# A change to a kernel

A Trainium2 kernel in Tile for eight cores. Each change is traced through the code before it is run; then its result is given, and at the end why.

## The reference

~~~python
import numpy as np
import jax
import jax.numpy as jnp
def _softmax(x, axis=-1):
    return jax.nn.softmax(x, axis=axis)
def _gelu(x):
    return jax.nn.gelu(x, approximate=True)
def _silu(x):
    return jax.nn.silu(x)
def _sigmoid(x):
    return jax.nn.sigmoid(x)
def _layernorm(x, axis=-1, eps=1e-05):
    m = jnp.mean(x, axis=axis, keepdims=True)
    v = jnp.var(x, axis=axis, keepdims=True)
    return (x - m) / jnp.sqrt(v + eps)
def _scatter_add(tgt, idx, src, axis=0):
    return tgt.at[idx].add(src)
def _segment_sum(src, seg, n):
    return jax.ops.segment_sum(src, seg, n)
kernel_name = 'mk_seq_preln_d1_jaxref_r8_dd4255'
def setup_float32(seed: int=0):
    np.random.seed(seed)
    _w = jnp.asarray
    def _L0_attn_setup():
        import jax, jax.numpy as jnp
        import numpy as np
        import math
        B_SZ, T, D_IN, D_OUT, N = (8, 512, 128, 128, 64)
        RMIN, RMAX, MAX_PHASE = (0.9, 1.0, 6.283)
        key = jax.random.key(0)
        ks = jax.random.split(key, 9)
        x = jax.random.normal(ks[0], (B_SZ, T, D_IN), dtype=jnp.float32)
        u1 = jax.random.uniform(ks[1], (N,), dtype=jnp.float32)
        u2 = jax.random.uniform(ks[2], (N,), dtype=jnp.float32)
        nu_log = jnp.log(-0.5 * jnp.log(u1 * (RMAX + RMIN) * (RMAX - RMIN) + RMIN ** 2))
        theta_log = jnp.log(MAX_PHASE * u2)
        lam_mod = jnp.exp(-jnp.exp(nu_log))
        gamma_log = jnp.log(jnp.sqrt(1.0 - jnp.square(lam_mod)))
        B_re = jax.random.normal(ks[3], (N, D_IN), dtype=jnp.float32) / math.sqrt(2 * D_IN)
        B_im = jax.random.normal(ks[4], (N, D_IN), dtype=jnp.float32) / math.sqrt(2 * D_IN)
        C_re = jax.random.normal(ks[5], (D_OUT, N), dtype=jnp.float32) / math.sqrt(N)
        C_im = jax.random.normal(ks[6], (D_OUT, N), dtype=jnp.float32) / math.sqrt(N)
        D = jax.random.normal(ks[7], (D_OUT, D_IN), dtype=jnp.float32) / math.sqrt(D_IN)
        return {'x': x, 'nu_log': nu_log, 'theta_log': theta_log, 'gamma_log': gamma_log, 'B_re': B_re, 'B_im': B_im, 'C_re': C_re, 'C_im': C_im, 'D': D}
    _L0_attn_in = _L0_attn_setup()
    def _L0_ffn_setup():
        import jax, jax.numpy as jnp
        import numpy as np
        B, T, C = (2, 64, 128)
        I = 512
        E = 8
        K = 2
        key = jax.random.key(0)
        ks = jax.random.split(key, 8)
        s = 0.02
        return {'x': jax.random.normal(ks[0], (B, T, C), jnp.float32), 'Wr1': jax.random.normal(ks[1], (C, C // 4), jnp.float32) * s, 'br1': jnp.zeros((C // 4,), jnp.float32), 'Wr2': jax.random.normal(ks[2], (C // 4, E), jnp.float32) * s, 'br2': jnp.zeros((E,), jnp.float32), 'Ws1': jax.random.normal(ks[3], (C, I), jnp.float32) * s, 'bs1': jnp.zeros((I,), jnp.float32), 'Ws2': jax.random.normal(ks[4], (I, C), jnp.float32) * s, 'bs2': jnp.zeros((C,), jnp.float32), 'We1': jax.random.normal(ks[5], (E, C, I), jnp.float32) * s, 'be1': jnp.zeros((E, I), jnp.float32), 'We2': jax.random.normal(ks[6], (E, I, C), jnp.float32) * s, 'be2': jnp.zeros((E, C), jnp.float32)}
    _L0_ffn_in = _L0_ffn_setup()
    _d = {'L0_attn_x': _L0_attn_in['x'], 'L0_attn_nu_log': _L0_attn_in['nu_log'], 'L0_attn_theta_log': _L0_attn_in['theta_log'], 'L0_attn_gamma_log': _L0_attn_in['gamma_log'], 'L0_attn_B_re': _L0_attn_in['B_re'], 'L0_attn_B_im': _L0_attn_in['B_im'], 'L0_attn_C_re': _L0_attn_in['C_re'], 'L0_attn_C_im': _L0_attn_in['C_im'], 'L0_attn_D': _L0_attn_in['D'], 'L0_ffn_Wr1': _L0_ffn_in['Wr1'], 'L0_ffn_br1': _L0_ffn_in['br1'], 'L0_ffn_Wr2': _L0_ffn_in['Wr2'], 'L0_ffn_br2': _L0_ffn_in['br2'], 'L0_ffn_Ws1': _L0_ffn_in['Ws1'], 'L0_ffn_bs1': _L0_ffn_in['bs1'], 'L0_ffn_Ws2': _L0_ffn_in['Ws2'], 'L0_ffn_bs2': _L0_ffn_in['bs2'], 'L0_ffn_We1': _L0_ffn_in['We1'], 'L0_ffn_be1': _L0_ffn_in['be1'], 'L0_ffn_We2': _L0_ffn_in['We2'], 'L0_ffn_be2': _L0_ffn_in['be2']}
    _x0 = _d['L0_attn_x']
    _d['L0_attn_x'] = jax.random.normal(jax.random.fold_in(jax.random.key(0), 1), (2, 1024, 128), dtype=_x0.dtype)
    del _x0
    return _d
def reference_float32(L0_attn_x, L0_attn_nu_log, L0_attn_theta_log, L0_attn_gamma_log, L0_attn_B_re, L0_attn_B_im, L0_attn_C_re, L0_attn_C_im, L0_attn_D, L0_ffn_Wr1, L0_ffn_br1, L0_ffn_Wr2, L0_ffn_br2, L0_ffn_Ws1, L0_ffn_bs1, L0_ffn_Ws2, L0_ffn_bs2, L0_ffn_We1, L0_ffn_be1, L0_ffn_We2, L0_ffn_be2):
    def _L0_attn_ref(x, nu_log, theta_log, gamma_log, B_re, B_im, C_re, C_im, D):
        import jax, jax.numpy as jnp
        import numpy as np
        import math
        B_SZ, T, D_IN, D_OUT, N = (8, 512, 128, 128, 64)
        RMIN, RMAX, MAX_PHASE = (0.9, 1.0, 6.283)
        lam = jnp.exp(-jnp.exp(nu_log) + 1j * jnp.exp(theta_log))
        gamma = jnp.exp(gamma_log)
        Bmat = B_re + 1j * B_im
        Bu = jnp.einsum('bti,ni->btn', x.astype(Bmat.dtype), Bmat) * gamma
        A = jnp.broadcast_to(lam, Bu.shape)
        def combine(e1, e2):
            a1, b1 = e1
            a2, b2 = e2
            return (a1 * a2, a2 * b1 + b2)
        _, states = jax.lax.associative_scan(combine, (A, Bu), axis=1)
        Cmat = C_re + 1j * C_im
        y = jnp.einsum('btn,on->bto', states, Cmat).real + jnp.einsum('bti,oi->bto', x, D)
        return y
    def _L0_ffn_ref(x, Wr1, br1, Wr2, br2, Ws1, bs1, Ws2, bs2, We1, be1, We2, be2):
        import jax, jax.numpy as jnp
        import numpy as np
        B, T, C = (2, 64, 128)
        I = 512
        E = 8
        K = 2
        Bb, Tt, Cc = x.shape
        xf = x.reshape(-1, Cc)
        logits = jax.nn.relu(xf @ Wr1 + br1) @ Wr2 + br2
        gates = jax.nn.softmax(logits, axis=-1)
        tg, ti = jax.lax.top_k(gates, K)
        tg = jax.nn.softmax(tg / K, axis=-1)
        out = jax.nn.silu(xf @ Ws1 + bs1) @ Ws2 + bs2
        for e in range(E):
            h = jax.nn.silu(xf @ We1[e] + be1[e]) @ We2[e] + be2[e]
            w = jnp.sum(tg * (ti == e), axis=-1)
            out = out + w[:, None] * h
        return out.reshape(Bb, Tt, Cc)
    x = L0_attn_x
    x = x + _L0_attn_ref(_layernorm(x, axis=-1), L0_attn_nu_log, L0_attn_theta_log, L0_attn_gamma_log, L0_attn_B_re, L0_attn_B_im, L0_attn_C_re, L0_attn_C_im, L0_attn_D)
    x = x + _L0_ffn_ref(_layernorm(x, axis=-1), L0_ffn_Wr1, L0_ffn_br1, L0_ffn_Wr2, L0_ffn_br2, L0_ffn_Ws1, L0_ffn_bs1, L0_ffn_Ws2, L0_ffn_bs2, L0_ffn_We1, L0_ffn_be1, L0_ffn_We2, L0_ffn_be2)
    return x
_drawn_inputs = setup_float32
def setup_float32(seed=0):
    import zlib
    import numpy as np
    out = dict(_drawn_inputs(seed))
    spreads = {'L0_ffn_br1': (0.0, 0.666),
     'L0_ffn_br2': (0.0, 0.1),
     'L0_ffn_bs1': (0.0, 0.566),
     'L0_ffn_bs2': (0.0, 0.1),
     'L0_ffn_be1': (0.0, 0.8),
     'L0_ffn_be2': (0.0, 0.1)}
    factors = {'L0_ffn_Wr1': 3.188}
    for name, (base, spread) in spreads.items():
        noise = np.random.default_rng([zlib.crc32(name.encode()), seed]).standard_normal(out[name].shape)
        drawn = base * np.exp(spread * noise) if base else spread * noise
        out[name] = jnp.asarray(drawn.astype(out[name].dtype))
    for name, factor in factors.items():
        out[name] = (out[name] * factor).astype(out[name].dtype)
    return out
def setup_inputs():
    return {k: jnp.asarray(v).astype(jnp.bfloat16) for k, v in setup_float32(0).items()}
def reference(**inputs):
    out = reference_float32(**{k: v.astype(jnp.float32) for k, v in inputs.items()})
    return jax.tree.map(lambda v: v.astype(jnp.bfloat16), out)
~~~

## The kernel

This version passes the check below.

~~~python
import math
import concourse.bass as bass
import concourse.tile as tile
from concourse import mybir
from concourse.libnrt import (
    PhysicalAddress,
    get_dma_mask_from_physical,
    logical_to_physical_core_id,
)
F32 = mybir.dt.float32
BF16 = mybir.dt.bfloat16
I32 = mybir.dt.int32
U32 = mybir.dt.uint32
AF = mybir.ActivationFunctionType
OP = mybir.AluOpType
ET = mybir.EngineType
N_ARMS = 512
CHUNK = 256
LN_EPS = 1e-5
def input_shard_spec():
    return {"L0_attn_x": ("core_a", ("core_b", "hbm"), None)}
def _phys(arm, rank):
    base = arm.logical - arm.logical % 8
    node = int(arm) // 128
    lg = base + rank
    return logical_to_physical_core_id(lg % 128, node & 1, trn_type="TRN2")
def _route(arm, rank):
    dst = PhysicalAddress.from_phys(_phys(arm, rank))
    mask = get_dma_mask_from_physical(arm.pa.phys % 128, dst.phys)
    return dst, mask
def _lowest(mask, n):
    out = 0
    for e in range(16):
        if mask >> e & 1 and n:
            out |= 1 << e
            n -= 1
    return out
def kernel(tc: tile.TileContext, ins: dict, outs: list) -> None:
    nc = tc.nc
    I = {k.replace("L0_attn_", "").replace("L0_ffn_", "f_"): v for k, v in ins.items()}
    out = outs[0]
    sb = tc.sbuf_pool(name="sb", bufs=1)
    ps = tc.psum_pool(name="ps", bufs=1)
    with sb as pool, ps as pp, nc.allow_low_precision(reason="bf16 activations"), \
            nc.allow_non_contiguous_dma(reason="small params"):
        _body(tc, nc, I, out, pool, pp)
def _body(tc, nc, I, out, pool, pp):
    groups = [list(range(8))]
    recv = pool.tile([128, 8, 2, 128], BF16, name="recv")
    gin = pool.tile([128, 3], BF16, name="gin")
    order = {ET.PE, ET.Activation, ET.DVE, ET.Pool, ET.SP}
    with tc.manual_schedule(engines=order):
        _work(tc, nc, I, out, pool, pp, recv, gin, groups)
def _work(tc, nc, I, out, pool, pp, recv, gin, groups):
    V, S, G, T, SP = nc.vector, nc.scalar, nc.gpsimd, nc.tensor, nc.sync
    E = 9
    def sbt(shape, dt, name):
        return pool.tile(shape, dt, name=name)
    def pst(shape, dt, tag):
        return pp.tile(shape, dt, name=tag, tag=tag, bufs={"A": 4, "B": 3, "D": 1}[tag])
    def spin(n):
        t = pst([128, 128], F32, "D")
        for _ in range(n):
            T.matmul(t[:], dz[:], dz[:], start=True, stop=True)
    lam = sbt([128, 3], BF16, "lam")
    x_sb = sbt([128, 2, 128], BF16, "x_sb")
    bcat = sbt([128, 128], BF16, "bcat")
    ccat = sbt([128, 128], BF16, "ccat")
    d_sb = sbt([128, 128], BF16, "d_sb")
    w1 = sbt([128, E, 512], BF16, "w1")
    w1t = sbt([128, E, 512], BF16, "w1t")
    w2 = sbt([128, E, 4, 128], BF16, "w2")
    wr1 = sbt([128, 32], BF16, "wr1")
    wr1t = sbt([128, 32], BF16, "wr1t")
    wr2 = sbt([33, 8], BF16, "wr2")
    b2 = sbt([E, 128], BF16, "b2")
    def dup(v):
        a = v[:]
        return bass.AP(a.tensor, a.offset, [[0, 2], [1, 64], [1, 1]])
    def row(v):
        return v[:].rearrange("(o i) -> o i", o=1)
    G.dma_start(out=bcat[64:128, :], in_=I["B_im"][:, :])
    SP.dma_start(out=x_sb[:], in_=I["x"][0].rearrange("(h p) f -> p h f", p=128))
    SP.dma_start(out=lam[:, 0:1], in_=dup(I["theta_log"]))
    SP.dma_start(out=bcat[0:64, :], in_=I["B_re"][:, :])
    SP.dma_start(out=lam[:, 1:2], in_=dup(I["nu_log"]))
    SP.dma_start(out=lam[:, 2:3], in_=dup(I["gamma_log"]))
    sched1 = (1, 2, 3, 0, 4, 5, 6, 7, 8)
    def load_w1(e, n=1):
        if e:
            SP.dma_start(out=w1[:, e:e + n, :], in_=I["f_We1"][e - 1:e - 1 + n].rearrange("e c i -> c e i"))
        else:
            SP.dma_start(out=w1[:, 0, :], in_=I["f_Ws1"][:, :])
    def load_w2(e, n=1):
        if e:
            SP.dma_start(out=w2[:, e:e + n],
                         in_=I["f_We2"][e - 1:e - 1 + n].rearrange("e (p b) c -> p e b c", b=4))
        else:
            SP.dma_start(out=w2[:, 0], in_=I["f_Ws2"].rearrange("(p b) c -> p b c", b=4))
    load_w1(1, 2)
    SP.dma_start(out=ccat[:, 0:64], in_=I["C_re"][:, :])
    SP.dma_start(out=ccat[:, 64:128], in_=I["C_im"][:, :])
    SP.dma_start(out=d_sb[:], in_=I["D"][:, :])
    load_w1(3, 2)
    load_w1(0)
    SP.dma_start(out=wr1[:], in_=I["f_Wr1"][:, :])
    SP.dma_start(out=wr1t[127:128, :], in_=row(I["f_br1"]))
    SP.dma_start(out=w1t[127:128, 1:9, :], in_=I["f_be1"][:, :].rearrange("(o e) i -> o e i", o=1))
    SP.dma_start(out=w1t[127:128, 0, :], in_=row(I["f_bs1"]))
    SP.dma_start(out=wr2[0:32, :], in_=I["f_Wr2"][:, :])
    SP.dma_start(out=wr2[32:33, :], in_=row(I["f_br2"]))
    load_w1(5, 2)
    load_w1(7, 2)
    load_w2(1, 2)
    load_w2(3, 2)
    load_w2(0)
    load_w2(5, 2)
    load_w2(7, 2)
    iq = sbt([128, 256], BF16, "iq")
    ident = iq[:, 0:128]
    proj = sbt([128, 128], BF16, "proj")
    cst = sbt([128, 8], F32, "cst")
    sg = sbt([128, 2], F32, "sg")
    zx = sbt([128, 256], BF16, "zx")
    r1 = sbt([33, 256], BF16, "r1")
    wgt = sbt([128, 2, 9], BF16, "wgt")
    stat = sbt([128, 2, 9], F32, "stat")
    stat2 = sbt([128, 2, 9], F32, "stat2")
    warm = sbt([128, 1], F32, "warm")
    dz = sbt([128, 128], BF16, "dz")
    V.memset(dz[:], 0.0)
    V.memset(cst[:, 0:1], math.pi / 2)
    S.activation(warm[:], cst[:, 0:1], AF.Silu)
    V.memset(iq[:], 0.0)
    V.memset(cst[:, 1:2], math.e)
    V.memset(cst[:, 2:3], math.exp(-1.0))
    V.memset(cst[:, 3:5], -0.5)
    V.memset(cst[:, 5:6], 256.0)
    V.memset(cst[:, 6:7], 0.0)
    V.memset(sg[:], -1.0)
    V.memset(sg[0:64, 0:1], 1.0)
    for st in (stat, stat2):
        V.memset(st[:, :, 6:9], 0.0)
        V.memset(st[:, :, 8:9], 128 * LN_EPS)
    V.memset(proj[:], 0.0)
    V.memset(gin[:], 0.0)
    V.memset(wgt[:], 1.0)
    V.memset(zx[:], 1.0)
    V.memset(r1[32:33, :], 1.0)
    def fill(dst, ncol, base, val):
        G.affine_select(out=dst, in_=dst, pattern=[[-1, ncol]], compare_op=OP.not_equal,
                        fill=val, base=base, channel_multiplier=1)
    tpos = sbt([128, 256], F32, "tpos")
    for arm in tc.SwitchCoreId([ET.Pool], n=N_ARMS):
        G.iota(tpos[:], pattern=[[1, 256]], base=CHUNK * (arm.logical % 4), channel_multiplier=0,
               allow_small_or_imprecise_dtypes=True)
    fill(ident, 128, 0, 1.0)
    fill(iq[:, 128:192], 64, -64, 1.0)
    fill(iq[:, 192:256], 64, 0, -1.0)
    fill(proj[:], 128, 0, 1.0)
    G.affine_select(out=proj[:], in_=proj[:], pattern=[[0, 128]], compare_op=OP.not_equal,
                    fill=-1.0, base=-127, channel_multiplier=1)
    tsc = sbt([128, 256], F32, "tsc")
    V.tensor_scalar(out=tsc[:], in0=tpos[:], scalar1=1.0 / (2 * math.pi), scalar2=None, op0=OP.mult)
    spin(32)
    par = sbt([128, 8], F32, "par")
    mv1 = sbt([128, 2, 2], F32, "mv1")
    rstd = sbt([128, 2], F32, "rstd")
    kint = sbt([128, 256], I32, "kint")
    frac = sbt([128, 2, 256], F32, "frac")
    cs = sbt([128, 2, 256], BF16, "cs")
    G.tensor_tensor(out=par[:, 0:1], in0=cst[:, 1:2], in1=lam[:, 0:1], op=OP.pow)
    for j in range(2):
        V.bn_stats(out=stat[:, j, 0:6], in_=x_sb[:, j])
    for j in range(2):
        V.bn_aggr(out=mv1[:, j], in_=stat[:, j])
    G.tensor_tensor(out=rstd[:], in0=mv1[:, :, 1], in1=cst[:, 3:5], op=OP.pow)
    xc = sbt([128, 2, 128], BF16, "xc")
    for j in range(2):
        V.tensor_scalar(out=xc[:, j], in0=x_sb[:, j], scalar1=mv1[:, j, 0:1], scalar2=None, op0=OP.subtract)
    V.tensor_scalar(out=kint[:], in0=tsc[:], scalar1=par[:, 0:1], scalar2=None, op0=OP.mult)
    V.scalar_tensor_tensor(out=frac[:, 1], in0=tsc[:], scalar=par[:, 0:1], in1=kint[:],
                           op0=OP.mult, op1=OP.subtract)
    G.tensor_tensor(out=par[:, 1:2], in0=cst[:, 1:2], in1=lam[:, 1:2], op=OP.pow)
    wT = pst([128, 256], F32, "B")
    T.matmul(wT[:], bcat[:], iq[:], start=True, stop=True)
    bu = sbt([128, 2, 128], BF16, "bu")
    G.tensor_tensor(out=par[:, 3:4], in0=cst[:, 2:3], in1=par[:, 1:2], op=OP.pow)
    xh = sbt([128, 2, 128], BF16, "xh")
    xT_ps = pst([128, 2, 128], BF16, "B")
    xT = sbt([128, 256], BF16, "xT")
    spin(2)
    S.copy(bu[:].rearrange("p k n -> p (k n)"), wT[:])
    for j in range(2):
        V.tensor_scalar(out=xh[:, j], in0=xc[:, j], scalar1=rstd[:, j:j + 1], scalar2=None, op0=OP.mult)
        T.transpose(xT_ps[:, j], xh[:, j], ident)
    S.activation(cs[:, 1], frac[:, 1], AF.Sin, scale=2 * math.pi)
    S.activation(frac[:, 0], frac[:, 1], AF.Abs)
    V.tensor_copy(out=xT[:], in_=xT_ps[:].rearrange("p h t -> p (h t)"))
    S.activation(cs[:, 0], frac[:, 0], AF.Sin, scale=-2 * math.pi, bias=cst[:, 0:1])
    uv = pst([128, 2, 256], F32, "A")
    spin(3)
    for k in (1, 0):
        T.matmul(uv[:, k], bu[:, k], xT[:], start=True, stop=True)
    enter = tc.collective(replica_groups=groups, shared_outs=[gin[:]], sems=1, alternate_barrier_sems=True)
    cc = enter.__enter__()
    G.tensor_tensor(out=par[:, 2:3], in0=cst[:, 1:2], in1=lam[:, 2:3], op=OP.pow)
    gam = sbt([128, 2], F32, "gam")
    G.tensor_tensor(out=gam[:], in0=sg[:], in1=par[:, 2:3].to_broadcast([128, 2]), op=OP.mult)
    G.tensor_tensor(out=par[:, 4:5], in0=par[:, 3:4], in1=cst[:, 5:6], op=OP.pow)
    iota8 = sbt([128, 2, 8], F32, "iota8")
    G.iota(iota8[:], pattern=[[0, 2], [1, 8]], base=0, channel_multiplier=0,
           allow_small_or_imprecise_dtypes=True)
    rf = sbt([128, 128], F32, "rf")
    rpow = sbt([128, 256], BF16, "rpow")
    V.tensor_tensor_scan(out=rf[:, 0:32], data0=par[:, 3:4].to_broadcast([128, 32]),
                         data1=cst[:, 6:7].to_broadcast([128, 32]),
                         initial=1.0, op0=OP.mult, op1=OP.add)
    for n in (32, 64):
        S.activation(rf[:, n:2 * n], rf[:, 0:n], AF.Copy, scale=rf[:, n - 1:n])
    S.copy(rpow[:, 0:128], rf[:])
    S.activation(rpow[:, 128:256], rf[:], AF.Copy, scale=rf[:, 127:128])
    csr = sbt([128, 2, 256], BF16, "csr")
    rot = sbt([128, 2, 256], BF16, "rot")
    for k in (1, 0):
        V.tensor_tensor(out=rot[:, k], in0=uv[:, k], in1=cs[:, k], op=OP.mult)
    win = sbt([128, 256], BF16, "win")
    V.tensor_tensor(out=win[:], in0=rot[:, 0], in1=rot[:, 1], op=OP.add)
    gs = sbt([128, 256], BF16, "gs")
    V.tensor_tensor_scan(out=gs[:], data0=par[:, 3:4].to_broadcast([128, 256]), data1=win[:],
                         initial=0.0, op0=OP.mult, op1=OP.add)
    for arm in tc.SwitchCoreId([ET.Pool], n=N_ARMS):
        rank = arm.logical % 8
        q = rank % 4
        if q == 3:
            cc.wait_entry_barrier(synchronizes=[gin[:]])
        for d in range(1, 4 - q):
            dst, mask = _route(arm, rank + d)
            cc.remote_dma(gin[:, 3 - d:4 - d], gs[:, 255:256], remote_sem=cc.sems[0],
                          pid=dst.pnc, routing_id=dst.rid, dma_engine_mask=_lowest(mask, 2))
        if q:
            cc.wait_inc(cc.sems[0], 2 * q, acquire=[gin[:]])
    enter.__exit__(None, None, None)
    def fold_mm(e):
        wp = pst([128, 512], F32, "A")
        T.matmul(wp[:], proj[:], w1[:, e], start=True, stop=True)
        return wp
    def fold(e, eng):
        wp = fold_mm(e)
        if eng is S:
            S.copy(w1t[0:127, e], wp[0:127])
        else:
            V.tensor_copy(out=w1t[0:127, e], in_=wp[0:127])
    cT = pst([128, 2, 128], BF16, "B")
    T.transpose(cT[:, 0], ccat[:], ident)
    T.transpose(cT[0:64, 1], ccat[:, 64:128], ident)
    T.transpose(cT[64:128, 1], ccat[:, 0:64], ident)
    dTp = pst([128, 128], BF16, "B")
    T.transpose(dTp[:], d_sb[:], ident)
    kc = sbt([128, 2, 128], BF16, "kc")
    for k in range(2):
        S.activation(kc[:, k], cT[:, k], AF.Copy, scale=gam[:, k:k + 1])
    dT = sbt([128, 128], BF16, "dT")
    S.copy(dT[:], dTp[:])
    fold(1, S)
    fold(2, S)
    fold(3, S)
    fold(4, S)
    spin(4)
    ypt = [pst([128, 128], F32, "B") for _ in range(2)]
    yp = [t[:] for t in ypt]
    pcs = sbt([128, 2, 256], BF16, "pcs")
    for k in range(2):
        V.tensor_tensor(out=pcs[:, k], in0=cs[:, k], in1=gs[:], op=OP.mult)
    for k in range(2):
        V.tensor_tensor(out=csr[:, k], in0=cs[:, k], in1=rpow[:], op=OP.mult)
    def toks(t, h):
        return t[:, h * 128:(h + 1) * 128]
    for j, y in enumerate(yp):
        T.matmul(y, ident, x_sb[:, j], start=True, stop=False)
        T.matmul(y, toks(xT[:], j), dT[:], start=False, stop=False)
        T.matmul(y, toks(pcs[:, 0], j), kc[:, 0], start=False, stop=False)
        T.matmul(y, toks(pcs[:, 1], j), kc[:, 1], start=False, stop=False)
    wr2h = sbt([33, 8], BF16, "wr2h")
    wrp = pst([128, 32], F32, "B")
    T.matmul(wrp[:], proj[:], wr1[:], start=True, stop=True)
    S.copy(wr1t[0:127, :], wrp[0:127, :])
    spin(6)
    g0 = sbt([128, 3], F32, "g0")
    V.tensor_tensor_scan(out=g0[:], data0=par[:, 4:5].to_broadcast([128, 3]), data1=gin[:],
                         initial=0.0, op0=OP.mult, op1=OP.add)
    kg = sbt([128, 2, 128], BF16, "kg")
    for k in range(2):
        V.tensor_scalar(out=kg[:, k], in0=kc[:, k], scalar1=g0[:, 2:3], scalar2=None, op0=OP.mult)
        for j, y in enumerate(yp):
            T.matmul(y, toks(csr[:, k], j), kg[:, k], start=False, stop=(k == 1))
    mv2 = sbt([128, 2, 2], F32, "mv2")
    rs2 = sbt([128, 2], F32, "rs2")
    yc = sbt([128, 2, 128], BF16, "yc")
    xn = sbt([128, 2, 128], BF16, "xn")
    acc = sbt([128, 2, 128], F32, "acc")
    for h in range(2):
        V.bn_stats(out=stat2[:, h, 0:6], in_=yp[h])
    for h in range(2):
        V.bn_aggr(out=mv2[:, h], in_=stat2[:, h])
    G.tensor_tensor(out=rs2[:], in0=mv2[:, :, 1], in1=cst[:, 3:5], op=OP.pow)
    G.dma_start(out=b2[0:8, :], in_=I["f_be2"][:, :])
    G.dma_start(out=b2[8:9, :], in_=row(I["f_bs2"]))
    ya = pst([128, 2, 128], F32, "B")
    for h in range(2):
        for a in range(2):
            o = ya[64 * a:64 * a + 64, h]
            pick = slice(128 * h + a, 128 * h + 128, 2)
            T.matmul(o, ident[:, a::2], x_sb[:, h], start=True, stop=False)
            T.matmul(o, xT[:, pick], dT[:], start=False, stop=False)
            for k in range(2):
                T.matmul(o, pcs[:, k, pick], kc[:, k], start=False, stop=False)
            for k in range(2):
                T.matmul(o, csr[:, k, pick], kg[:, k], start=False, stop=(k == 1))
    fold(0, S)
    fold(5, S)
    f6 = fold_mm(6)
    for h in range(2):
        V.tensor_scalar(out=yc[:, h], in0=yp[h], scalar1=mv2[:, h, 0:1], scalar2=None, op0=OP.subtract)
    V.tensor_scalar(out=wr2h[:], in0=wr2[:], scalar1=0.5, scalar2=None, op0=OP.mult)
    zp = [pst([128, 128], F32, t) for t in "DB"]
    perm = ident.rearrange("p (m a) -> p a m", a=2)
    V.tensor_scalar(out=xn[:, 0], in0=yc[:, 0], scalar1=rs2[:, 0:1], scalar2=None, op0=OP.mult)
    V.tensor_scalar(out=xn[:, 1], in0=yc[:, 1], scalar1=rs2[:, 1:2], scalar2=None, op0=OP.mult)
    for h in range(2):
        T.matmul(zp[h][:].rearrange("p (a m) -> p a m", a=2), xn[:, h], perm, start=True, stop=True)
    f7 = fold_mm(7)
    f8 = fold_mm(8)
    V.tensor_copy(out=zx[0:127, 0:128], in_=zp[0][0:127, :])
    S.copy(zx[0:127, 128:256], zp[1][0:127, :])
    S.copy(w1t[0:127, 6], f6[0:127])
    V.tensor_copy(out=w1t[0:127, 7], in_=f7[0:127])
    hss, hsh = {}, {}
    def up_mm(e, g):
        hp = pst([128, 2, 256], F32, "A")
        for k in range(2):
            T.matmul(hp[:, k], w1t[:, e, 2 * g + k::4], zx[:], start=True, stop=True)
        return hp
    def up(e, g):
        up_act(e, g, up_mm(e, g))
    def up_act(e, g, hp):
        hs = pool.tile([128, 2, 256], BF16, name="hs", tag="hs", bufs=12)
        S.activation(hs[:], hp[:], AF.Silu)
        hss[e, g] = hs
    def up_half(e, h):
        hp = pst([128, 4, 128], F32, "A")
        for b in range(4):
            T.matmul(hp[:, b], w1t[:, e, b::4], toks(zx[:], h), start=True, stop=True)
        hs = pool.tile([128, 4, 128], BF16, name="hs", tag="hs", bufs=12)
        S.activation(hs[:], hp[:], AF.Silu)
        hsh[e, h] = hs
    def down(e, h, o):
        for b in range(4):
            if (e, h) in hsh:
                hs = hsh[e, h][:, b]
            else:
                hs = toks(hss[e, b // 2][:, b % 2], h)
            T.matmul(o, hs, w2[:, e, b], start=(b == 0), stop=(b == 3 and e > 0))
    def down_half(e, h, tag):
        o = pst([128, 128], F32, tag)
        down(e, h, o[:])
        combine(e, h, o[:])
    w = sbt([128, 2, 8], F32, "w")
    res = [sbt([128, 128], BF16, f"res{h}") for h in range(2)]
    def combine(e, h, o):
        V.scalar_tensor_tensor(out=acc[:, h] if e < 8 else res[h][:], in0=o,
                               scalar=w[:, h, e - 1:e], in1=acc[:, h],
                               op0=OP.mult, op1=OP.add)
    rp = pst([32, 256], F32, "D")
    T.matmul(rp[:], wr1t[:], zx[:], start=True, stop=True)
    V.tensor_scalar(out=r1[0:32, :], in0=rp[:], scalar1=0.0, scalar2=None, op0=OP.max)
    V.tensor_copy(out=w1t[0:127, 8], in_=f8[0:127])
    V.tensor_copy(out=acc[:], in_=ya[:])
    up(1, 0)
    up(1, 1)
    u20 = up_mm(2, 0)
    lp = pst([128, 2, 8], F32, "D")
    for h in range(2):
        T.matmul(lp[:, h], r1[:, h * 128:(h + 1) * 128], wr2h[:], start=True, stop=True)
    rt = sbt([128, 2, 48], F32, "rt")
    m8, th, rc, eq0, eq1, sc = (rt[:, :, 8 * k:8 * k + 8] for k in range(6))
    idx = sbt([128, 2, 8], U32, "idx")
    idf = sbt([128, 2, 8], F32, "idf")
    wab = sbt([128, 2, 2, 8], F32, "wab")
    for h in range(2):
        V.max(out=m8[:, h], in_=lp[:, h])
    V.tensor_tensor(out=th, in0=m8[:, :, 0:1].to_broadcast([128, 2, 8]), in1=m8, op=OP.subtract)
    S.activation(th, th, AF.Tanh)
    up_act(2, 0, u20)
    for h in range(2):
        V.max_index(out=idx[:, h], in_max=m8[:, h], in_values=lp[:, h])
    V.tensor_copy(out=idf[:, :, 0:2], in_=idx[:, :, 0:2])
    for k, eq in enumerate((eq0, eq1)):
        V.tensor_tensor(out=eq, in0=iota8[:], in1=idf[:, :, k:k + 1].to_broadcast([128, 2, 8]),
                        op=OP.is_equal)
    V.tensor_scalar(out=th, in0=th, scalar1=1.0, scalar2=None, op0=OP.add)
    V.tensor_scalar(out=eq0, in0=eq0, scalar1=0.5, scalar2=None, op0=OP.mult)
    V.reciprocal(out=rc, in_=th)
    V.scalar_tensor_tensor(out=wab[:, 0], in0=eq1, scalar=0.5, in1=eq0, op0=OP.mult, op1=OP.add)
    V.tensor_reduce(out=sc[:, :, 0:1], in_=rc, axis=mybir.AxisListType.X, op=OP.add)
    V.scalar_tensor_tensor(out=wab[:, 1], in0=eq1, scalar=-0.5, in1=eq0, op0=OP.mult, op1=OP.add)
    V.tensor_scalar(out=sc[:, :, 1:2], in0=sc[:, :, 0:1], scalar1=-4.0, scalar2=16.0, op0=OP.mult, op1=OP.add)
    V.reciprocal(out=sc[:, :, 2:3], in_=sc[:, :, 1:2])
    V.scalar_tensor_tensor(out=sc[:, :, 3:4], in0=rc[:, :, 1:2], scalar=1.0, in1=sc[:, :, 2:3],
                           op0=OP.subtract, op1=OP.mult)
    obank = {}
    def down2(e):
        obank[e] = pst([128, 2, 128], F32, "B")
        for h in range(2):
            down(e, h, obank[e][:, h])
    def combine2(e):
        for h in range(2):
            combine(e, h, obank[e][:, h])
    up(2, 1)
    up(3, 0)
    up(3, 1)
    S.activation(sc[:, :, 4:5], sc[:, :, 3:4], AF.Tanh)
    for h in range(2):
        V.scalar_tensor_tensor(out=w[:, h], in0=wab[:, 1, h], scalar=sc[:, h, 4:5], in1=wab[:, 0, h],
                               op0=OP.mult, op1=OP.add)
    V.tensor_copy(out=wgt[:, :, 0:8], in_=w[:])
    down2(1)
    up(0, 0)
    up(0, 1)
    down2(2)
    combine2(1)
    up(4, 0)
    up(4, 1)
    down2(3)
    combine2(2)
    up(5, 0)
    up(5, 1)
    wts = sbt([9, 2, 128], BF16, "wts")
    wtp = pst([9, 2, 128], BF16, "D")
    for h in range(2):
        T.transpose(wtp[:, h], wgt[:, h, :], ident)
    V.tensor_copy(out=wts[:], in_=wtp[:])
    combine2(3)
    down2(4)
    combine2(4)
    up_half(6, 0)
    up_half(7, 0)
    o0 = pst([128, 2, 128], F32, "D")
    for h in range(2):
        down(0, h, o0[:, h])
        T.matmul(o0[:, h], wts[:, h], b2[:], start=False, stop=True)
    V.tensor_tensor(out=acc[:], in0=acc[:], in1=o0[:], op=OP.add)
    up_half(8, 0)
    up_half(6, 1)
    down_half(5, 0, "B")
    down_half(6, 0, "B")
    up_half(7, 1)
    down_half(5, 1, "B")
    down_half(7, 0, "B")
    up_half(8, 1)
    down_half(6, 1, "B")
    down_half(8, 0, "A")
    down_half(7, 1, "B")
    down_half(8, 1, "A")
    for h in range(1):
        G.memset(recv[:].rearrange("m r a c -> m (r a c)").bitcast(F32), 0.0)
    pieces = ((0, 0, 8), (1, 0, 6), (1, 6, 8))
    with tc.collective(replica_groups=groups, shared_outs=[recv[:]], sems=3, alternate_barrier_sems=True) as cc:
        for arm in tc.SwitchCoreId([ET.Pool], n=N_ARMS):
            if arm.logical % 8 == 0:
                for p, (h, lo, hi) in enumerate(pieces):
                    cc.wait_inc(cc.sems[p], (hi - lo) * 16, acquire=[recv[64 * h:64 * h + 64, lo:hi]])
        rows = out.rearrange("b (q h m a) c -> h m (b q) (a c)", q=4, h=2, a=2)
        for h, lo, hi in pieces:
            SP.dma_start(
                out=rows[h, :, lo:hi],
                in_=recv[64 * h:64 * h + 64, lo:hi].rearrange("m r a c -> m r (a c)"),
            )
        for arm in tc.SwitchCoreId([ET.Pool], n=N_ARMS):
            rank = arm.logical % 8
            dst, mask = _route(arm, 0)
            for p, (h, lo, hi) in enumerate(pieces):
                if lo <= rank < hi:
                    for a in range(2):
                        cc.remote_dma(recv[64 * h:64 * h + 64, rank, a, :], res[h][64 * a:64 * a + 64, :],
                                      remote_sem=cc.sems[p], pid=dst.pnc, routing_id=dst.rid,
                                      dma_engine_mask=_lowest(mask, 8))
~~~

## The check

Each version is built for the chip and then run in the instruction-level simulator with its race detector on. The run must end, and the outputs must be finite and agree with the reference within bounds. A version can fail by a data race, a semaphore race, a deadlock, NaN or inf, wrong values, a read of memory that it has not written, or a refusal by the build. The simulator fills memory that was never written with NaN and refuses most reads of bytes that still belong to an earlier tile. Tile gives a tile its slot at its first write; tiles of one tag take their slots in the order in which the code first writes them, while other ready work may be reordered; a deadlock over slots is found when the kernel is built.

## Change 1, to the kernel above

~~~diff
--- before.py
+++ after.py
@@ -71,14 +71,16 @@
     w1t = sbt([128, E, 512], BF16, "w1t")
     w2 = sbt([128, E, 4, 128], BF16, "w2")
     wr1 = sbt([128, 32], BF16, "wr1")
-    wr1t = sbt([128, 32], BF16, "wr1t")
-    wr2 = sbt([33, 8], BF16, "wr2")
-    b2 = sbt([E, 128], BF16, "b2")
+    wr1t = sbt([128, 128], BF16, "wr1t")
+    wr2 = sbt([128, 8], BF16, "wr2")
+    b2 = sbt([128, 128], BF16, "b2")
     def dup(v):
         a = v[:]
         return bass.AP(a.tensor, a.offset, [[0, 2], [1, 64], [1, 1]])
     def row(v):
         return v[:].rearrange("(o i) -> o i", o=1)
+    V.memset(wr1t[:], 0.0)
+    V.memset(wr2[:], 0.0)
     G.dma_start(out=bcat[64:128, :], in_=I["B_im"][:, :])
     SP.dma_start(out=x_sb[:], in_=I["x"][0].rearrange("(h p) f -> p h f", p=128))
     SP.dma_start(out=lam[:, 0:1], in_=dup(I["theta_log"]))
@@ -104,7 +106,7 @@
     load_w1(3, 2)
     load_w1(0)
     SP.dma_start(out=wr1[:], in_=I["f_Wr1"][:, :])
-    SP.dma_start(out=wr1t[127:128, :], in_=row(I["f_br1"]))
+    SP.dma_start(out=wr1t[127:128, 0:32], in_=row(I["f_br1"]))
     SP.dma_start(out=w1t[127:128, 1:9, :], in_=I["f_be1"][:, :].rearrange("(o e) i -> o e i", o=1))
     SP.dma_start(out=w1t[127:128, 0, :], in_=row(I["f_bs1"]))
     SP.dma_start(out=wr2[0:32, :], in_=I["f_Wr2"][:, :])
@@ -122,8 +124,8 @@
     cst = sbt([128, 8], F32, "cst")
     sg = sbt([128, 2], F32, "sg")
     zx = sbt([128, 256], BF16, "zx")
-    r1 = sbt([33, 256], BF16, "r1")
-    wgt = sbt([128, 2, 9], BF16, "wgt")
+    r1 = sbt([128, 256], BF16, "r1")
+    wgt = sbt([128, 2, 128], BF16, "wgt")
     stat = sbt([128, 2, 9], F32, "stat")
     stat2 = sbt([128, 2, 9], F32, "stat2")
     warm = sbt([128, 1], F32, "warm")
@@ -144,8 +146,11 @@
         V.memset(st[:, :, 8:9], 128 * LN_EPS)
     V.memset(proj[:], 0.0)
     V.memset(gin[:], 0.0)
-    V.memset(wgt[:], 1.0)
+    V.memset(b2[:], 0.0)
+    V.memset(wgt[:], 0.0)
+    V.memset(wgt[:, :, 8:9], 1.0)
     V.memset(zx[:], 1.0)
+    V.memset(r1[:], 0.0)
     V.memset(r1[32:33, :], 1.0)
     def fill(dst, ncol, base, val):
         G.affine_select(out=dst, in_=dst, pattern=[[-1, ncol]], compare_op=OP.not_equal,
@@ -281,10 +286,10 @@
         T.matmul(y, toks(xT[:], j), dT[:], start=False, stop=False)
         T.matmul(y, toks(pcs[:, 0], j), kc[:, 0], start=False, stop=False)
         T.matmul(y, toks(pcs[:, 1], j), kc[:, 1], start=False, stop=False)
-    wr2h = sbt([33, 8], BF16, "wr2h")
+    wr2h = sbt([128, 8], BF16, "wr2h")
     wrp = pst([128, 32], F32, "B")
     T.matmul(wrp[:], proj[:], wr1[:], start=True, stop=True)
-    S.copy(wr1t[0:127, :], wrp[0:127, :])
+    S.copy(wr1t[0:127, 0:32], wrp[0:127, :])
     spin(6)
     g0 = sbt([128, 3], F32, "g0")
     V.tensor_tensor_scan(out=g0[:], data0=par[:, 4:5].to_broadcast([128, 3]), data1=gin[:],
@@ -371,9 +376,9 @@
         V.scalar_tensor_tensor(out=acc[:, h] if e < 8 else res[h][:], in0=o,
                                scalar=w[:, h, e - 1:e], in1=acc[:, h],
                                op0=OP.mult, op1=OP.add)
-    rp = pst([32, 256], F32, "D")
+    rp = pst([128, 256], F32, "D")
     T.matmul(rp[:], wr1t[:], zx[:], start=True, stop=True)
-    V.tensor_scalar(out=r1[0:32, :], in0=rp[:], scalar1=0.0, scalar2=None, op0=OP.max)
+    V.tensor_scalar(out=r1[0:32, :], in0=rp[0:32, :], scalar1=0.0, scalar2=None, op0=OP.max)
     V.tensor_copy(out=w1t[0:127, 8], in_=f8[0:127])
     V.tensor_copy(out=acc[:], in_=ya[:])
     up(1, 0)
@@ -435,8 +440,8 @@
     combine2(2)
     up(5, 0)
     up(5, 1)
-    wts = sbt([9, 2, 128], BF16, "wts")
-    wtp = pst([9, 2, 128], BF16, "D")
+    wts = sbt([128, 2, 128], BF16, "wts")
+    wtp = pst([128, 2, 128], BF16, "D")
     for h in range(2):
         T.transpose(wtp[:, h], wgt[:, h, :], ident)
     V.tensor_copy(out=wts[:], in_=wtp[:])
~~~

### Trace

1. Hunks in order.
 - Hunk 1: `wr1t` goes from [128,32] to [128,128], `wr2` from [33,8] to [128,8], `b2` from [9,128] to [128,128]. `V.memset(wr1t[:], 0.0)` and `V.memset(wr2[:], 0.0)` are added ahead of the first DMA.
 - Hunk 2: the `br1` DMA writes `wr1t[127:128, 0:32]`.
 - Hunk 3: `r1` goes from 33 to 128 partitions, `wgt` from [128,2,9] to [128,2,128].
 - Hunk 4: memsets of `b2` to 0, `wgt` to 0 with column 8 at 1, and `r1` to 0 before its row 32 becomes 1.
 - Hunk 5: `wr2h` becomes [128,8]; the ScalarE copy goes to `wr1t[0:127, 0:32]`.
 - Hunk 6: `rp` (tag "D") goes from [32,256] to [128,256]; the relu reads `rp[0:32, :]`.
 - Hunk 7: `wts` and `wtp` (tag "D") grow from 9 to 128 partitions.
 No semaphore, collective or tag count is altered.

2. Writers of `wr1t`. Its one reader is `T.matmul(rp[:], wr1t[:], zx[:], ...)`, which now reads all 128 by 128 elements.
 - Columns 32..127 on every partition come only from the memset, so they are 0.
 - Row 127, columns 0..31, comes from `SP.dma_start(out=wr1t[127:128, 0:32], in_=row(I["f_br1"]))`. The source is [1,32], so the shapes agree.
 - Rows 0..126, columns 0..31, come from `S.copy(wr1t[0:127, 0:32], wrp[0:127, :])`. `wrp` is [128,32], so the source is [127,32].
 Could the memset land after the DMA and erase `br1`? The memset is traced first, and both touch row 127 of one tile. That is a write after a write across DVE and a DMA, which Tile tracks and orders with a semaphore. The copy on ScalarE comes after the memset in the same way. No byte is unwritten.

3. Can the new wait on the SP queue close a cycle? The two early memsets have no input and stand first in the DVE stream, before `V.memset(dz[:], 0.0)`. DVE reaches them waiting on nothing. SP reaches the `br1` DMA after its earlier loads and waits for that memset; the `wr2` DMAs wait likewise. No DVE instruction before those memsets needs an SP load. The wait is always met.

4. `wr2` and `wr2h`. After the memset, `wr2[0:32, :]` receives `f_Wr2` (32 by 8) and `wr2[32:33, :]` receives `f_br2` (1 by 8). Rows 33..127 stay 0. `V.tensor_scalar(out=wr2h[:], in0=wr2[:], scalar1=0.5, ...)` reads [128,8] and writes [128,8], all in SBUF from partition 0. `wr2h` rows 33..127 are 0. The read waits for both DMAs and needs nothing else.

5. `rp` in PSUM. Per partition it takes 256 × 4 = 1024 bytes, inside one 2 KiB bank, with N = 256 against the 512 limit. Stationary `wr1t` is K = 128, M = 128; moving `zx` is K = 128, N = 256; output [128,256]. The shapes agree. Rows 0..31 hold the old result, because the first 32 stationary columns carry the same values. Rows 32..127 are sums of zeros times `zx`.
 Is `zx` finite on all 128 rows? `V.memset(zx[:], 1.0)` covers everything, and rows 0..126 are overwritten from `zp`. Yes.
 Does the larger zero region harm another group? The Trainium skill's PSUM page says that a `first_mm` matmul clears the bits of its whole bank over the quadrants it writes, now four instead of one. Tag "D" has `bufs` 1, so that bank holds no other live tile. The previous holder, `zp[0]`, was last read by `V.tensor_copy(out=zx[0:127, 0:128], in_=zp[0][0:127, :])`, before the first write of `rp` and itself an input of that matmul. Tile releases the slot after that read.

6. `r1`. On DVE in order: memset of all [128,256] to 0, then `V.memset(r1[32:33, :], 1.0)`, then the relu into rows 0..31. Does row 32 end at 1? The second memset is later on the same queue, the overlap is a tracked write after write, and the relu leaves row 32 alone. The relu's operands are [32,256] on both sides, one PSUM input and an SBUF output, both from partition 0.
 The logits matmul takes `r1[:, h*128:(h+1)*128]` as [128,128] and `wr2h[:]` as [128,8]: K = 128 on both sides. Rows 0..31 give the hidden product, row 32 gives 1 × 0.5·`br2`, and rows 33..127 give 0 × 0. Nothing unwritten is multiplied, so no NaN enters. The halving that the router arithmetic expects is unchanged.

7. `lp` takes the "D" slot next. Its first write must follow the relu's read of `rp`; the logits matmul reads `r1`, so the data order is the same as the slot order. `lp` is then read by `V.max` and `V.max_index`, both traced before `wtp` is written. `wtp` comes from `wgt`, which depends on `w`, which depends on those results. No later holder of "D" is waited on by an earlier one.

8. `wgt`. The memset to 0 covers [128,2,128]; the second memset puts 1 in column 8 of both halves; `V.tensor_copy(out=wgt[:, :, 0:8], in_=w[:])` fills columns 0..7. Could the copy disturb column 8? Its columns are 0..7, so no. Columns 9..127 remain 0. `w` has both halves written by `for h in range(2): V.scalar_tensor_tensor(out=w[:, h], ...)` before it.

9. `wtp` and `wts`. `T.transpose(wtp[:, h], wgt[:, h, :], ident)` takes [128,128] in and gives [128,128] out, bf16 in and out. The tile is 2 × 128 × 2 = 512 bytes per partition, in one bank. The Trainium skill's PSUM page warns that a transpose of 2-byte elements writes slots in pairs and clears the bank's bits. Each half is 128 unit-step elements starting at byte 0 or 256, so each pair is an aligned word. The second transpose clears bits but not the first half's data, and nothing accumulates.
 `V.tensor_copy(out=wts[:], in_=wtp[:])` reads all 128 partitions, all of them written now. Rows 0..7 of `wts` are weights, row 8 is ones, and rows 9..127 are transposed zeros.

10. `b2`. The DVE memset covers [128,128] before `G.dma_start(out=b2[0:8, :], ...)` and `G.dma_start(out=b2[8:9, :], ...)`, both traced much later. The overlap is tracked, so the biases are written last. Does GpSimd stall for ever on it? That memset stands in the initial DVE block, behind memsets and nothing that needs GpSimd. It is met.
 The reader is `T.matmul(o0[:, h], wts[:, h], b2[:], start=False, stop=True)`: [128,128] by [128,128] into [128,128]. It adds rows 0..8 and then zeros times zeros. It follows `down(0, h, o0[:, h])`, whose first matmul has `start=True`. Half 0 is finished before half 1's start clears the bank's bits, so no sum is lost.

11. Space. `wr1t` adds 192 bytes per partition and `wgt` 476; the other tiles gain partitions only, which the allocator already reserved. The growth is small. PSUM stays at 4 + 3 + 1 banks.

12. Weighing. The riskiest new access is the full-K read of `r1` and `wr2h` in the logits matmul, where unwritten rows would fail the check as a read of memory that it has not written. `V.memset(r1[:], 0.0)` and `V.memset(wr2[:], 0.0)` close it. The other candidate, a memset erasing a bias row, is closed by trace order and tracked overlap. Every added term is 0 × 0 or a zero column, so the values match the earlier version. The forecast is that it passes.

Verdict before the run: it passes the check (chance of passing: 96 in 100).

### Result

The version passed the check.

## Why change 1 passed

A near version gave wrong values:

~~~text
AssertionError: relative error 1.324633e-01 > 2e-2
assert 0.13246326552430476 < 0.02
~~~

From that version to this one:

~~~diff
--- before.py
+++ after.py
@@ -80,4 +80,6 @@
     def row(v):
         return v[:].rearrange("(o i) -> o i", o=1)
+    V.memset(wr1t[:], 0.0)
+    V.memset(wr2[:], 0.0)
     G.dma_start(out=bcat[64:128, :], in_=I["B_im"][:, :])
     SP.dma_start(out=x_sb[:], in_=I["x"][0].rearrange("(h p) f -> p h f", p=128))
@@ -129,6 +131,4 @@
     warm = sbt([128, 1], F32, "warm")
     dz = sbt([128, 128], BF16, "dz")
-    V.memset(wr1t[:], 0.0)
-    V.memset(wr2[:], 0.0)
     V.memset(dz[:], 0.0)
     V.memset(cst[:, 0:1], math.pi / 2)
~~~

The place that could most easily break is the order between the zero fills and the bias loads. `wr1t` row 127 and `wr2` rows 0 to 32 are filled by DMAs on the SP queue: `SP.dma_start(out=wr1t[127:128, 0:32], in_=row(I["f_br1"]))` and the two `wr2` loads. `V.memset(wr1t[:], 0.0)` and `V.memset(wr2[:], 0.0)` cover the same bytes. Tile orders two overlapping writes as the code traces them, so whichever is written later in the code wins. Here both memsets stand before the first DMA, and the loaded values survive.

In the near version the two memsets stood after `dz` was made, below all those loads. The order was still enforced, so no race was reported, but in the wrong direction: `br1`, `Wr2` and `br2` were zeroed. Every logit is then 0 and the router likely weighs experts by ties, which fits the finite relative error 1.324633e-01 against 2e-2.

The other padding adds nothing: `r1`, `wgt` and `b2` are zeroed before their live rows or columns are written, so each extra product is zero. The ordering rule comes from the Tile description of tracked write-after-write dependencies; the near run agrees with it.

The trace in hindsight. The forecast was right. Step 2 decided it, by asking whether the memset could erase `br1` and closing on trace order; step 4 applied the same to `wr2`, though only as "After the memset". Recounted: `wr1t` grows 96 × 2 = 192 bytes, `wgt` 2 × 119 × 2 = 476, `rp` takes 1024 bytes and `wtp` 512; all as stated. PSUM tags stay at 4 + 3 + 1 = 8 banks. The result settles the doubts on the widened contraction rows and on the waits added to the SP queue, within the simulator only; a chip run is not run.

To carry over. When a memset is added to pad a tile that DMAs also fill, check that it is traced before those loads: Tile will faithfully order a later memset after them, and the loaded data is lost without any race report.
